# A change to a kernel

A Trainium2 kernel in Tile for eight cores. Each change is traced through the code before it is run; then its result is given, and at the end why.

## The inputs

From the reference program:

~~~python
kernel_name = 'mk_recurrent_d1_jaxref_r8_3e0b0f'
~~~

The reference program's inputs, by name, type and shape, before any split over the cores:

~~~text
L0_attn_x: bfloat16 [8, 512, 128]
L0_attn_Wq: bfloat16 [128, 128]
L0_attn_Wk: bfloat16 [128, 128]
L0_attn_Wv: bfloat16 [128, 128]
L0_attn_Wo: bfloat16 [128, 128]
L0_attn_compressibility: bfloat16 [16, 1, 1]
L0_attn_phase_threshold: bfloat16 [16, 1, 1]
L0_ffn_norm1_w: bfloat16 [128]
L0_ffn_norm2_w: bfloat16 [128]
L0_ffn_wq: bfloat16 [128, 128]
L0_ffn_wk: bfloat16 [128, 128]
L0_ffn_wv: bfloat16 [128, 128]
L0_ffn_wo: bfloat16 [128, 128]
L0_ffn_router_w: bfloat16 [128, 8]
L0_ffn_sh_gate: bfloat16 [128, 256]
L0_ffn_sh_up: bfloat16 [128, 256]
L0_ffn_sh_down: bfloat16 [256, 128]
L0_ffn_e_gate: bfloat16 [8, 128, 256]
L0_ffn_e_up: bfloat16 [8, 128, 256]
L0_ffn_e_down: bfloat16 [8, 256, 128]
~~~

## The kernel

This version passes the check below.

~~~python
import numpy as np
import ml_dtypes
import concourse.bass as bass
import concourse.tile as tile
from concourse import mybir
F32 = mybir.dt.float32
BF = mybir.dt.bfloat16
F16 = mybir.dt.float16
AF = mybir.ActivationFunctionType
OP = mybir.AluOpType
AX = mybir.AxisListType
RSQ8 = 8.0**-0.5
SHIFT = -141.0
LIM_MAX = 127000.0
LIM_MEAN = 1100.0
def input_shard_spec():
    return {"L0_attn_x": (("core_a", "core_b", "hbm"), None, None)}
def _consts():
    p = np.arange(128)
    ident = np.eye(128, dtype=np.float32)
    causal = (p[:, None] <= p[None, :]).astype(np.float32)
    oneB = np.stack([(p % 4 == 3) & (p % 32 < 8), SHIFT * (p % 32 == 3)], axis=1).astype(np.float32)
    maskA = (((p[:, None] % 32) // 16 == np.arange(2)[None, :]) & (p[:, None] % 16 < 8)).astype(np.float32)
    oneA = (((p[:, None] % 32) // 16 == np.arange(2)[None, :]) & (p[:, None] % 16 == 8)).astype(np.float32)
    iota = np.tile(np.arange(8, dtype=np.float32)[None, :], (128, 1))
    selA = np.zeros((16, 2, 128), np.float32)
    for g in range(2):
        for pp in range(128):
            selA[4 * (pp // 32) + 2 * g + (pp % 32) // 16, g, pp] = 1.0
    rowA = np.stack([p % 16 < 8, p % 16 == 8] * 2, axis=1)
    f32 = np.concatenate([oneB, maskA, oneA, iota, rowA, ident], axis=1).astype(np.float32)
    selE = np.zeros((8, 8, 128), np.float32)
    for e in range(8):
        selE[e, e, :] = 1.0
    hsel = (4 * (p // 32) + p % 4)[:, None] == np.arange(16)[None, :]
    bf = np.concatenate([ident, causal, causal, hsel], axis=1)
    b16 = ml_dtypes.bfloat16
    return f32, selA.reshape(16, 256), bf.astype(b16), selE.reshape(8, 1024).astype(b16)
def kernel(tc, ins, outs):
    nc = tc.nc
    out = outs[0]
    cf_np, sA_np, cb_np, sE_np = _consts()
    cf_d = nc.inline_tensor(cf_np, name="consts_f")
    sA_d = nc.inline_tensor(sA_np, name="consts_sa")
    cb_d = nc.inline_tensor(cb_np, name="consts_b")
    sE_d = nc.inline_tensor(sE_np, name="consts_se")
    I = {k[3:]: v[tuple(slice(None) for _ in v.shape)] for k, v in ins.items()}
    with (
        tc.sbuf_pool(name="cst", bufs=1) as cst,
        tc.sbuf_pool(name="wrk", bufs=2) as wrk,
        tc.psum_pool(name="pss", bufs=3) as pss,
        tc.psum_pool(name="psa", bufs=1) as psa,
    ):
        def sb(name, shape, dt=F32):
            return cst.tile(list(shape), dt, name=name)
        def ps2(dt=F32):
            return pss.tile([128, 2, 512 if dt == F32 else 1024], dt, tag="s", name="s")
        def bankof(tag, shape=(128, 512), dt=F32):
            return psa.tile(list(shape), dt, tag=tag, name=tag)
        x = sb("x", [128, 4, 128], BF)
        nc.sync.dma_start(out=x[:], in_=I["attn_x"][0].rearrange("(p t) d -> p t d", t=4))
        cb = sb("cb", cb_np.shape, BF)
        nc.scalar.dma_start(out=cb[:], in_=cb_d[:, :])
        wA = sb("wA", [128, 4, 128], BF)
        small = sb("small", [128, 4], BF)
        nc.scalar.dma_start(out=small[0:16, 2:3], in_=I["attn_compressibility"].rearrange("h a b -> h (a b)"))
        nc.sync.dma_start(out=wA[:, 0, :], in_=I["attn_Wq"][:, :])
        nc.scalar.dma_start(out=small[0:16, 3:4], in_=I["attn_phase_threshold"].rearrange("h a b -> h (a b)"))
        nc.sync.dma_start(out=wA[:, 1, :], in_=I["attn_Wk"][:, :])
        nc.scalar.preload_act_table_set("natural_log_exp_and_others")
        selA = sb("selA", [16, 256])
        nc.sync.dma_start(out=selA[:], in_=sA_d[:, :])
        cf = sb("cf", cf_np.shape)
        nc.sync.dma_start(out=cf[:], in_=cf_d[:, :])
        wB = sb("wB", [128, 4, 128], BF)
        nc.gpsimd.dma_start(out=wA[:, 2, :], in_=I["attn_Wv"][:, :])
        nc.gpsimd.dma_start(out=wB[:, 0, :], in_=I["ffn_wq"][:, :])
        nc.sync.dma_start(out=wB[:, 1, :], in_=I["ffn_wk"][:, :])
        nc.sync.dma_start(out=small[:, 0:1], in_=I["ffn_norm1_w"].unsqueeze(1))
        nc.sync.dma_start(out=wB[:, 2, :], in_=I["ffn_wv"][:, :])
        nc.sync.dma_start(out=wA[:, 3, :], in_=I["attn_Wo"][:, :])
        nc.sync.dma_start(out=wB[:, 3, :], in_=I["ffn_wo"][:, :])
        nc.sync.dma_start(out=small[:, 1:2], in_=I["ffn_norm2_w"].unsqueeze(1))
        rw = sb("rw", [128, 8], BF)
        nc.sync.dma_start(out=rw[:], in_=I["ffn_router_w"][:, :])
        selE = sb("selE", [8, 1024], BF)
        nc.sync.dma_start(out=selE[:], in_=sE_d[:, :])
        gw = sb("gw", [128, 9, 256], BF)
        uw = sb("uw", [128, 9, 256], BF)
        dw = sb("dw", [128, 9, 2, 128], BF)
        nc.sync.dma_start(out=gw[:, 8, :], in_=I["ffn_sh_gate"][:, :])
        nc.sync.dma_start(out=uw[:, 8, :], in_=I["ffn_sh_up"][:, :])
        nc.sync.dma_start(out=dw[:, 8], in_=I["ffn_sh_down"].rearrange("(f p) d -> p f d", p=128))
        oneB, qshift, maskA, oneA, iota = cf[:, 0:1], cf[:, 1:2], cf[:, 2:4], cf[:, 4:6], cf[:, 6:14]
        rowA, identf = cf[:, 14:18], cf[:, 18:146]
        identb, causal, hsel = cb[:, 0:128], cb[:, 128:384], cb[:, 384:400]
        mhalf = sb("mhalf", [128, 2])
        nc.gpsimd.memset(mhalf[:], -0.5)
        wqA = sb("wqA", [128, 2, 128], BF)
        wkA = sb("wkA", [128, 2, 128], BF)
        nc.gpsimd.memset(wqA[:].bitcast(F32), 0.0)
        nc.gpsimd.memset(wkA[:].bitcast(F32), 0.0)
        qkB = sb("qkB", [128, 2, 4, 512], BF)
        wqk = sb("wqk", [128, 2, 4, 8, 4], BF)
        vA = sb("vA", [128, 16, 2, 96], BF)
        vB = sb("vB", [128, 16, 2, 96], F16)
        for v in (vA, vB):
            nc.gpsimd.memset(v[:, :, :, 16:48].bitcast(F32), 0.0)
            for mh in range(2):
                nc.gpsimd.memset(v[:, :, mh, :].rearrange("p a (m c) -> p a m c", c=48)[:, :, :, 8:16], 1.0)
        prologue = tc.manual_schedule()
        prologue.__enter__()
        st = sb("st", [128, 4, 6])
        mv = sb("mv", [128, 4, 2])
        for t in range(4):
            nc.vector.bn_stats(st[:, t, :], x[:, t, :])
        for t in range(4):
            nc.vector.bn_aggr(mv[:, t, :], st[:, t, :])
        vv = sb("vv", [128, 2, 4])
        nc.vector.tensor_scalar(vv[:, 0, :], mv[:, :, 1], 1e-5, None, op0=OP.add)
        nc.vector.tensor_scalar(vv[:, 1, :], mv[:, :, 1], 1.0 + 1e-6, 1e-11, op0=OP.mult, op1=OP.add)
        lv, rr, sv = sb("lv", [128, 2, 4]), sb("rr", [128, 2, 4]), sb("sv", [16, 8])
        nc.scalar.activation(lv[:], vv[:], AF.Ln)
        nc.scalar.activation(sv[:, 0:1], small[0:16, 2:3], AF.Abs)
        nc.scalar.activation(rr[:], lv[:], AF.Exp, scale=-0.5)
        nc.scalar.activation(sv[:, 1:2], sv[:, 0:1], AF.Exp, scale=-1.0)
        nc.scalar.activation(sv[:, 2:3], sv[:, 1:2], AF.Ln, bias=1.0)
        rA, rB = rr[:, 0, :], rr[:, 1, :]
        xn = sb("xn", [128, 4, 128], BF)
        hn = sb("hn", [128, 4, 128])
        xn32 = sb("xn32", [128, 4, 128])
        def xn_op(t):
            nc.vector.tensor_scalar(xn[:, t, :], x[:, t, :], mv[:, t, 0:1], rA[:, t : t + 1], op0=OP.subtract, op1=OP.mult)
        xn_op(0)
        xn_op(1)
        nc.vector.tensor_scalar(sv[:, 3:4], small[0:16, 2:3], 0.0, 1e-6, op0=OP.max, op1=OP.add)
        nc.vector.tensor_tensor(sv[:, 4:5], sv[:, 2:3], sv[:, 3:4], op=OP.add)
        xn_op(2)
        nc.vector.reciprocal(sv[:, 5:6], sv[:, 4:5])
        xn_op(3)
        nc.vector.tensor_scalar(sv[:, 6:7], sv[:, 5:6], RSQ8, None, op0=OP.mult)
        nc.vector.scalar_tensor_tensor(sv[:, 7:8], small[0:16, 3:4], -1.0, sv[:, 5:6], op0=OP.mult, op1=OP.mult)
        for t in range(4):
            nc.vector.tensor_scalar(hn[:, t, :], x[:, t, :], mv[:, t, 0:1], rB[:, t : t + 1], op0=OP.subtract, op1=OP.mult)
        ptw = ps2(BF)
        for n in range(2):
            nc.tensor.transpose(ptw[:, 0, 128 * n : 128 * n + 128], wA[:, n, :], identb)
        for n, dst in enumerate((wqA, wkA)):
            src = ptw[:, 0, 128 * n : 128 * n + 128].rearrange("p (i g c) -> p g i c", i=4, g=2)
            for g in range(2):
                d = dst[:, g, :].rearrange("p (c s) -> p c s", s=16)[:, :, 0:8]
                nc.scalar.activation(d, src[:, g].rearrange("p i (b d) -> p i b d", b=2), AF.Copy)
        pxt = ps2(BF)
        for t in range(4):
            nc.tensor.transpose(pxt[:, 0, 128 * t : 128 * t + 128], xn[:, t, :], identb)
        xT = sb("xT", [128, 512], BF)
        nc.scalar.activation(xT[:].rearrange("c (p t) -> c t p", t=4), pxt[:, 0, 0:512].rearrange("c (t p) -> c t p", t=4), AF.Copy)
        psc = ps2()
        for g in range(2):
            nc.tensor.matmul(psc[:, 0, 2 * g : 2 * g + 2], lhsT=selA[:, 128 * g : 128 * g + 128], rhs=sv[:, 6:8], start=True, stop=True)
        sbA = sb("sbA", [128, 4])
        nc.vector.tensor_tensor(sbA[:], psc[:, 0, 0:4], rowA, op=OP.mult)
        nc.scalar.preload_act_table_set("sigmoid_and_others")
        nrm = sb("nrm", [128, 2])
        nc.gpsimd.tensor_copy(nrm[:, 0:1], small[:, 0:1])
        for n in range(2):
            nc.gpsimd.tensor_copy(wqk[:, n], wB[:, n, :].rearrange("p (i m d) -> p i d m", i=4, m=4))
        nc.gpsimd.tensor_copy(qkB[:, 0].rearrange("p m q -> p (m q)"), qshift.broadcast_to([128, 2048]))
        nc.gpsimd.tensor_copy(qkB[:, 1].rearrange("p m q -> p (m q)"), oneB.broadcast_to([128, 2048]))
        prologue.__exit__(None, None, None)
        qA = sb("qA", [128, 2, 512], BF)
        kA = sb("kA", [128, 4, 512], BF)
        def projA_k(g, b, pk):
            nc.vector.tensor_scalar(kA[:, 2 * g + b, :], pk[:], maskA[:, b : b + 1], oneA[:, b : b + 1], op0=OP.mult, op1=OP.add)
        def projA_k(g, b, pk):
            nc.vector.tensor_scalar(kA[:, 2 * g + b, :], pk, maskA[:, b : b + 1], oneA[:, b : b + 1], op0=OP.mult, op1=OP.add)
        def projA(g):
            pq = bankof("accB")[:]
            pk = ps2()[:, 0, :] if g == 0 else bankof("accA")[:]
            nc.tensor.matmul(pq, lhsT=wqA[:, g, :], rhs=xT[:], start=True, stop=True)
            nc.tensor.matmul(pk, lhsT=wkA[:, g, :], rhs=xT[:], start=True, stop=True)
            nc.vector.tensor_scalar(qA[:, g, :], pq, sbA[:, 2 * g : 2 * g + 1], sbA[:, 2 * g + 1 : 2 * g + 2], op0=OP.mult, op1=OP.add)
            if g == 0:
                nc.scalar.activation(kA[:, 0, :], pk, AF.Identity, bias=oneA[:, 0:1], scale=maskA[:, 0:1])
                return pk
            projA_k(g, 0, pk)
            projA_k(g, 1, pk)
        wvo = sb("wvo", [128, 2, 128], BF)
        hT = sb("hT", [128, 512], BF)
        hL = sb("hL", [128, 512], BF)
        qk2 = sb("qk2", [128, 2, 2, 512], BF)
        def wv_prep(tag):
            ptv = bankof(tag, (128, 1024), BF)
            for n in range(2):
                nc.tensor.transpose(ptv[:, 128 * n : 128 * n + 128], wA[:, 2 + n, :], identb)
            nc.vector.tensor_copy(wvo[:].rearrange("p n c -> p (n c)"), ptv[:, 0:256])
        def h_prep():
            pht = bankof("accA")
            for t in range(4):
                nc.tensor.transpose(pht[:, 128 * t : 128 * t + 128], hn[:, t, :], identf)
            nc.vector.tensor_scalar(hT[:], pht[:], nrm[:, 0:1], None, op0=OP.mult)
            nc.vector.scalar_tensor_tensor(hL[:], pht[:], nrm[:, 0:1], hT[:], op0=OP.mult, op1=OP.subtract)
        def vproj(dst, parts, w, tag):
            pv = bankof(tag)
            for t in range(4):
                for n, lhs in enumerate(parts):
                    nc.tensor.matmul(pv[:, 128 * t : 128 * t + 128], lhsT=lhs[:, 128 * t : 128 * t + 128], rhs=w, start=n == 0, stop=n == len(parts) - 1)
            src = pv[:].rearrange("p (a h m c) -> p a h m c", a=16, h=2, m=2)
            for mh in range(2):
                d = dst[:, :, mh, :].rearrange("p a (m c) -> p a m c", c=48)[:, :, :, 0:8]
                nc.vector.tensor_copy(d, src[:, :, mh])
        def projB(n, tag):
            pq = bankof(tag)
            w = wqk[:, n].rearrange("p i d m -> p (i d m)")
            nc.tensor.matmul(pq[:], lhsT=w, rhs=hT[:], start=True, stop=False)
            nc.tensor.matmul(pq[:], lhsT=w, rhs=hL[:], start=False, stop=True)
            if n == 0:
                nc.vector.tensor_copy(qk2[:, n, 0, :], pq[:])
            else:
                nc.vector.tensor_scalar(qk2[:, n, 0, :], pq[:], 1.0, 0.0, op0=OP.mult, op1=OP.add, accum_out=gd[:, 0:1])
            nc.gpsimd.tensor_tensor(sq[:, n, :], qk2[:, n, 0, :], qk2[:, n, 0, :], op=OP.mult)
            nc.vector.tensor_tensor(qk2[:, n, 1, :], pq[:], qk2[:, n, 0, :], op=OP.subtract)
            scr = tc.dram_tile([2, 128, 512], BF, name=f"scr{n}")
            nc.sync.dma_start(out=scr.rearrange("a p q -> p a q"), in_=qk2[:, n])
            scrs[n] = scr
        scrs = {}
        def spread():
            for n in range(2):
                for r, part in enumerate(((0, 0, 1), (0, 1, 0))[n]):
                    dst = qkB[:].rearrange("(j r) n m q -> j r n (m q)", r=4)[:, r, n]
                    nc.sync.dma_start(out=dst, in_=scrs[n][part].rearrange("(j m) q -> j (m q)", m=4))
        def expert_loads():
            for h in range(2):
                es = slice(4 * h, 4 * h + 4)
                nc.sync.dma_start(out=gw[:, es, :], in_=I["ffn_e_gate"][es].rearrange("e d f -> d e f"))
                nc.sync.dma_start(out=uw[:, es, :], in_=I["ffn_e_up"][es].rearrange("e d f -> d e f"))
                nc.sync.dma_start(
                    out=dw[:, es].rearrange("p e f d -> p (e f) d"),
                    in_=I["ffn_e_down"][es].rearrange("e (f p) d -> p (e f) d", p=128),
                )
        sq = sb("sq", [128, 2, 512], BF)
        gd = sb("gd", [128, 1])
        km = sb("km", [128, 1], BF)
        gh = sb("gh", [16, 8])
        flag = sb("flag", [1, 1], mybir.dt.int32)
        def guard_norms():
            nc.vector.scalar_tensor_tensor(km[:], gd[:], 512.0**-2, gd[:], op0=OP.mult, op1=OP.mult)
            pn, pm = ps2(), bankof("accB")
            for n in range(2):
                nc.tensor.matmul(pn[0:16, n, :], lhsT=hsel, rhs=sq[:, n, :], start=True, stop=True)
            nc.tensor.matmul(pm[0:16, 0:1], lhsT=hsel, rhs=km[:], start=True, stop=True)
            nc.vector.reduce_max(gh[:, 0:2], pn[0:16], axis=AX.X)
            nc.vector.scalar_tensor_tensor(gh[:, 2:3], pm[0:16, 0:1], LIM_MAX / LIM_MEAN, gh[:, 1:2], op0=OP.mult, op1=OP.max)
            nc.vector.tensor_tensor(gh[:, 3:4], gh[:, 2:3], gh[:, 0:1], op=OP.mult)
            nc.vector.tensor_scalar(gh[:, 4:5], gh[:, 3:4], LIM_MAX, None, op0=OP.is_gt)
        def guard_flag():
            pf = bankof("accB")
            nc.tensor.matmul(pf[0:1, 0:1], lhsT=gh[:, 4:5], rhs=gh[:, 4:5], start=True, stop=True)
            nc.vector.tensor_copy(flag[:], pf[0:1, 0:1])
        def guard():
            eng = (mybir.EngineType.PE, mybir.EngineType.DVE, mybir.EngineType.SP)
            bad = nc.values_load(flag[0:1, 0:1], engines=eng, min_val=0, max_val=16)
            with tc.If(bad > 0):
                Mx = sb("Mx", [128, 4, 4, 4])
                for m in range(4):
                    for qt in range(4):
                        for p in range(2):
                            ps = ps2()
                            for j in range(2):
                                r = slice(32 * (2 * p + j), 32 * (2 * p + j) + 32)
                                nc.tensor.matmul(ps[:, j, :], lhsT=qkB[r, 0, m, 128 * qt : 128 * qt + 128], rhs=qkB[r, 1, m, :], start=True, stop=True)
                            nc.vector.reduce_max(Mx[:, qt, m, 2 * p : 2 * p + 2], ps[:], axis=AX.X)
                Mb = sb("Mb", [128, 2, 4, 16], BF)
                mv_ = Mx[:].rearrange("p t m i -> p t (m i)")
                nc.vector.tensor_scalar(mv_, mv_, -1.0, SHIFT, op0=OP.mult, op1=OP.add)
                nc.vector.tensor_copy(Mb[:, 0], mv_)
                nc.vector.tensor_tensor(Mb[:, 1], mv_, Mb[:, 0], op=OP.subtract)
                Mt = sb("Mt", [16, 2, 512], BF)
                for n in range(2):
                    pt = ps2(BF)
                    for qt in range(4):
                        nc.tensor.transpose(pt[0:16, 0, 128 * qt : 128 * qt + 128], Mb[:, n, qt, :], identb)
                    nc.vector.tensor_copy(Mt[:, n, :], pt[0:16, 0, 0:512])
                for n in range(2):
                    for m in range(4):
                        nc.sync.dma_start(out=qkB[:].rearrange("(i s) n m q -> i s n m q", s=32)[:, 3 + 4 * n, 0, m, :], in_=Mt[4 * m : 4 * m + 4, n, :])
        acc = {}
        def bank(key, tag):
            if key not in acc:
                acc[key] = bankof(tag)
            return acc[key]
        def vsl(v, kt, i, m):
            return v[:, kt * 4 + i, m // 2, 32 * (m % 2) : 32 * (m % 2) + 32]
        def s_B(hf, m, kp, p):
            ps = ps2()
            for k in range(2):
                kt = 2 * kp + k
                for j in range(2):
                    i = 2 * p + j
                    r = slice(32 * i, 32 * i + 32)
                    nc.tensor.matmul(ps[:, j, 256 * k : 256 * k + 256], lhsT=qkB[r, 1, m, 128 * kt : 128 * kt + 128], rhs=qkB[r, 0, m, 256 * hf : 256 * hf + 256], start=True, stop=True)
            return ps
        def act_B(hf, m, kp, p, ps):
            P = wrk.tile([128, 2, 2, 256], BF, tag="PB", name="PB", bufs=6)
            nc.scalar.activation(P[:].rearrange("p a b c -> p (a b c)"), ps[:].rearrange("p a b -> p (a b)"), AF.Exp, scale=RSQ8)
            return P
        def av_B(hf, m, kp, Ps):
            X = bank(("B", hf), "accB")
            for k in range(2):
                kt = 2 * kp + k
                first, last = (m % 2 == 0 and kt == 0), (m % 2 == 1 and kt == 3)
                for i in range(4):
                    nc.tensor.matmul(X[32 * i : 32 * i + 32, 256 * (m // 2) : 256 * (m // 2) + 256], lhsT=vsl(vB, kt, i, m), rhs=Ps[i // 2][:, i % 2, k, :], start=first, stop=last, skip_group_check=True)
        A_N = (512, 512, 256)
        A_D = (128, 256, 128)
        A_P = (((0, 0, 0, 512),), ((3, 0, 384, 128), (1, 128, 128, 384)), ((2, 0, 256, 256),))
        def s_A(m, p, kind):
            ps = ps2()
            for kt, c, q0, nq in A_P[kind]:
                for j in range(2):
                    i = 2 * p + j
                    r = slice(32 * i, 32 * i + 32)
                    nc.tensor.matmul(ps[:, j, c : c + nq], lhsT=kA[r, m, 128 * kt : 128 * kt + 128], rhs=qA[r, m // 2, q0 : q0 + nq], start=True, stop=True)
            return ps
        def act_A(m, p, kind, ps):
            n = A_N[kind]
            T = wrk.tile([128, 2, 512], F32, tag="T", name="T", bufs=12)
            nc.scalar.activation(T[:, :, 0:n], ps[:, :, 0:n], AF.Sigmoid, scale=2.0)
            return T
        def dve_A(m, p, kind, T):
            n, nd = A_N[kind], A_D[kind]
            P = wrk.tile([128, 2, 512], BF, tag="PA", name="PA", bufs=12)
            nc.vector.scalar_tensor_tensor(P[:, :, 0:n], T[:, :, 0:n], -1.0, T[:, :, 0:n], op0=OP.add, op1=OP.mult)
            mk = causal[:, 0:nd].unsqueeze(1).broadcast_to([128, 2, nd])
            nc.gpsimd.tensor_tensor(P[:, :, 0:nd], P[:, :, 0:nd], mk, op=OP.mult)
            return P
        def av_A(m, p, kind, P):
            X = bank(("A", m // 2), "accA")
            for kt, c, q0, nq in A_P[kind]:
                first = m % 2 == 0 and kt == 0
                last = m % 2 == 1 and kt == 2
                for j in range(2):
                    i = 2 * p + j
                    nc.tensor.matmul(X[32 * i : 32 * i + 32, q0 : q0 + nq], lhsT=vsl(vA, kt, i, m), rhs=P[:, j, c : c + nq], start=first, stop=last, skip_group_check=True)
        ZA = sb("ZA", [128, 16, 32], F16)
        sA = sb("sA", [128, 512])
        def finish_A(mh):
            X = bank(("A", mh), "accA")
            TX = wrk.tile([128, 16, 2, 16], F32, tag="TX", name="TX", bufs=2)
            nc.vector.transpose(TX[:].rearrange("p a b c -> p (a b c)"), X[:])
            rd = wrk.tile([128, 16, 2], F32, tag="rd", name="rd", bufs=2)
            nc.vector.tensor_scalar(rd[:], TX[:, :, :, 8], -2.5e-7, None, op0=OP.add)
            nc.vector.reciprocal(rd[:], rd[:])
            zz = ZA[:].rearrange("p a (h m d) -> p a h m d", h=2, m=2)[:, :, mh]
            nc.vector.tensor_tensor(zz, TX[:, :, :, 0:8], rd[:].unsqueeze(3).broadcast_to([128, 16, 2, 8]), op=OP.mult)
        ctxA = sb("ctxA", [128, 512], F16)
        def ctx_A():
            nc.vector.transpose(ctxA[:], ZA[:].rearrange("p a b -> p (a b)"))
        def post_A():
            cv = ctxA[:].rearrange("c (p t) -> c t p", t=4)
            pa = ps2()
            for t in range(4):
                nc.tensor.matmul(pa[:, 0, 128 * t : 128 * t + 128], lhsT=cv[:, t, :], rhs=wvo[:, 1, :], start=True, stop=True)
            nc.scalar.activation(sA[:], pa[:, 0, :], AF.Copy)
        X2 = sb("X2", [128, 512])
        h2b = sb("h2b", [128, 512], BF)
        xe = sb("xe", [128, 8, 256], BF)
        cw = sb("cw", [128, 2, 8])
        def chain(hf):
            def pb(dt=F32):
                if hf == 0:
                    return ps2(dt)[:, 0, :]
                return bankof("accB", (128, 512) if dt == F32 else (128, 1024), dt)[:]
            def w(name, shape, dt=F32):
                return wrk.tile(list(shape), dt, tag=name, name=name, bufs=2)
            hs = slice(256 * hf, 256 * hf + 256)
            cs = [slice(256 * hf + 128 * t, 256 * hf + 128 * t + 128) for t in range(2)]
            ctx, X = w("ctxB", [128, 256], F16), bank(("B", hf), "accB")
            TX = w("TXB", [128, 2, 8, 2, 16])
            nc.vector.transpose(TX[:].rearrange("p h a b c -> p (h a b c)"), X[:])
            rd = w("rdB", [128, 2, 8, 2])
            nc.vector.reciprocal(rd[:], TX[:, :, :, :, 8])
            Z = w("ZB", [128, 8, 32], F16)
            for mh in range(2):
                zz = Z[:].rearrange("p a (h m d) -> p a h m d", h=2, m=2)[:, :, mh]
                nc.vector.tensor_tensor(zz, TX[:, mh, :, :, 0:8], rd[:, mh].unsqueeze(3).broadcast_to([128, 8, 2, 8]), op=OP.mult)
            nc.vector.transpose(ctx[:], Z[:].rearrange("p a b -> p (a b)"))
            yield
            px = pb()
            for t in range(2):
                nc.tensor.matmul(px[:, 128 * t : 128 * t + 128], lhsT=ctx[:, 128 * t : 128 * t + 128], rhs=wB[:, 3, :], start=True, stop=True)
            nc.vector.tensor_tensor(X2[:, hs], px[:, 0:256], xn32[:].rearrange("p t d -> p (t d)")[:, hs], op=OP.add)
            ms, junk, r2 = w("ms", [128, 2]), w("junk", [128, 256]), w("r2", [128, 2])
            for t in range(2):
                jt = junk[:, 128 * t : 128 * t + 128]
                if hf == 0:
                    nc.vector.scalar_tensor_tensor(jt, X2[:, cs[t]], 1.0 / 128, X2[:, cs[t]], op0=OP.mult, op1=OP.mult, accum_out=ms[:, t : t + 1])
                else:
                    nc.scalar.activation(jt, X2[:, cs[t]], AF.Square, scale=128.0**-0.5, accum_out=ms[:, t : t + 1])
            nc.vector.tensor_scalar(ms[:], ms[:], 1e-6, None, op0=OP.add)
            nc.gpsimd.tensor_tensor(r2[:], ms[:], mhalf[:], op=OP.pow)
            yield
            h2 = w("h2", [128, 256])
            for t in range(2):
                c = slice(128 * t, 128 * t + 128)
                if hf == 0:
                    nc.vector.tensor_scalar(h2[:, c], X2[:, cs[t]], r2[:, t : t + 1], None, op0=OP.mult)
                else:
                    nc.scalar.activation(h2[:, c], X2[:, cs[t]], AF.Copy, scale=r2[:, t : t + 1])
            yield
            ph2 = pb()
            for t in range(2):
                c = slice(128 * t, 128 * t + 128)
                nc.tensor.transpose(ph2[:, c], h2[:, c], identf)
            h2l = w("h2l", [128, 256], BF)
            if hf == 0:
                nc.vector.tensor_scalar(h2b[:, hs], ph2[:, 0:256], nrm[:, 1:2], None, op0=OP.mult)
            else:
                nc.scalar.activation(h2b[:, hs], ph2[:, 0:256], AF.Copy, scale=nrm[:, 1:2])
            nc.vector.scalar_tensor_tensor(h2l[:], ph2[:, 0:256], nrm[:, 1:2], h2b[:, hs], op0=OP.mult, op1=OP.subtract)
            yield
            pl = pb()[:, 0:16].rearrange("p (t e) -> p t e", t=2)
            for t in range(2):
                nc.tensor.matmul(pl[:, t, :], lhsT=h2b[:, cs[t]], rhs=rw[:], start=True, stop=False)
                nc.tensor.matmul(pl[:, t, :], lhsT=h2l[:, 128 * t : 128 * t + 128], rhs=rw[:], start=False, stop=True)
            lg, mx, ix = w("lg", [128, 2, 8]), w("mx", [128, 2, 8]), w("ix", [128, 2, 8], mybir.dt.uint32)
            nc.vector.tensor_copy(lg[:], pl)
            for t in range(2):
                nc.vector.max(mx[:, t, :], lg[:, t, :])
            ee, th = w("ee", [128, 2, 8]), w("th", [128, 2, 8])
            nc.vector.tensor_tensor(ee[:], mx[:], mx[:, :, 0:1].broadcast_to([128, 2, 8]), op=OP.subtract)
            yield
            nc.scalar.activation(th[:], ee[:], AF.Tanh, scale=0.5)
            for t in range(2):
                nc.vector.max_index(ix[:, t, :], mx[:, t, :], lg[:, t, :])
            ixf = w("ixf", [128, 2, 2])
            nc.vector.tensor_copy(ixf[:], ix[:, :, 0:2])
            oh = w("oh", [128, 2, 2, 8])
            io = iota.unsqueeze(1).broadcast_to([128, 2, 8])
            for k in range(2):
                nc.vector.tensor_tensor(oh[:, k], io, ixf[:, :, k : k + 1].broadcast_to([128, 2, 8]), op=OP.is_equal)
            yield
            om, sm, dd, u = w("om", [128, 2, 8]), w("sm", [128, 2]), w("dd", [128, 2]), w("u", [128, 2])
            nc.vector.tensor_scalar(om[:], th[:], -1.0, 1.0, op0=OP.mult, op1=OP.add)
            nc.vector.reciprocal(om[:], om[:])
            nc.vector.scalar_tensor_tensor(om[:], th[:], 1.0, om[:], op0=OP.add, op1=OP.mult)
            nc.vector.reduce_sum(sm[:], om[:], axis=AX.X)
            nc.vector.reciprocal(sm[:], sm[:])
            nc.vector.scalar_tensor_tensor(dd[:], om[:, :, 1], -1.0, sm[:], op0=OP.add, op1=OP.mult)
            yield
            nc.scalar.activation(u[:], dd[:], AF.Tanh, scale=-0.5)
            yield
            w12 = w("w12", [128, 2, 2])
            nc.vector.tensor_scalar(w12[:, :, 0], u[:], 0.5, 0.5, op0=OP.mult, op1=OP.add)
            nc.vector.tensor_scalar(w12[:, :, 1], u[:], -0.5, 0.5, op0=OP.mult, op1=OP.add)
            for k in range(2):
                nc.vector.tensor_tensor(oh[:, k], oh[:, k], w12[:, :, k : k + 1].broadcast_to([128, 2, 8]), op=OP.mult)
            if hf == 1:
                nc.vector.tensor_tensor(cw[:], oh[:, 0], oh[:, 1], op=OP.add)
                return
            cmb = w("cmb", [128, 2, 8], BF)
            nc.vector.tensor_tensor(cmb[:], oh[:, 0], oh[:, 1], op=OP.add)
            yield
            pct, cT = pb(BF), w("cT", [8, 256], BF)
            for t in range(2):
                nc.tensor.transpose(pct[0:8, 128 * t : 128 * t + 128], cmb[:, t, :], identb)
            nc.vector.tensor_copy(cT[:], pct[0:8, 0:256])
            for g in range(2):
                yield
                pc = ps2()
                for k in range(4):
                    e = 4 * g + k
                    nc.tensor.matmul(pc[:, k // 2, 256 * (k % 2) : 256 * (k % 2) + 256], lhsT=selE[:, 128 * e : 128 * e + 128], rhs=cT[:], start=True, stop=True)
                pcv = pc[:].rearrange("p a (b n) -> p (a b) n", b=2)
                nc.vector.tensor_tensor(xe[:, 4 * g : 4 * g + 4, :], pcv, h2b[:, hs].unsqueeze(1).broadcast_to([128, 4, 256]), op=OP.mult)
        every = [sb(f"every{h}", [128, 8, 256], BF) for h in range(2)]
        mine = [sb(f"mine{h}", [128, 256], BF) for h in range(2)]
        eorder = [8] + list(range(8))
        xf = x[:].rearrange("p t d -> p (t d)")
        ov = out.rearrange("r (p t) d -> p r t d", t=4)
        units = []
        for g in range(2):
            units += [("A", m, p, kind) for m in (2 * g, 2 * g + 1) for kind in range(3) for p in range(2)]
            units += [("B", g, m, kp, p) for m in range(4) for kp in range(2) for p in range(2)]
        with tc.manual_schedule():
            pk0 = projA(0)
            h_prep()
            projA_k(0, 1, pk0)
            todo = {}
            def at(step, f, *a):
                todo.setdefault(step, []).append((f, a))
            def pool_misc():
                nc.gpsimd.tensor_copy(nrm[:, 1:2], small[:, 1:2])
                for t in range(4):
                    nc.gpsimd.tensor_scalar(xn32[:, t, :], x[:, t, :], mv[:, t, 0:1], rA[:, t : t + 1], op0=OP.subtract, op1=OP.mult)
            ch = [chain(0), chain(1)]
            def step_chain(hf):
                next(ch[hf], None)
            def stt(n):
                state["P", n] = dve_A(*units[n][1:], state.pop(("T", n)))
            def flush_A(n0):
                for n in (n0, n0 + 1):
                    av_A(*units[n][1:], state.pop(("P", n)))
            at(-1, projB, 0, "accB")
            at(-1, lambda: s_of(2))
            at(-1, projB, 1, "accA")
            at(-1, spread)
            at(3, vproj, vB, (hT, hL), wB[:, 2, :], "accA")
            at(4, guard_norms)
            at(6, wv_prep, "accA")
            at(8, guard_flag)
            at(8, vproj, vA, (xT,), wvo[:, 0, :], "accA")
            at(9, guard)
            at(9, expert_loads)
            at(12, projA, 1)
            for k in range(12):
                at(8 + k, stt, k)
            at(0, pool_misc)
            for k, stp in enumerate((18, 19, 20, 21, 22, 24)):
                at(stp, flush_A, 2 * k)
            at(24, finish_A, 0)
            for stp in (29, 36, 39, 42, 44, 46, 47, 48, 49, 50, 51, 53):
                at(stp, step_chain, 0)
            for k in range(12):
                at(30 + k, stt, 28 + k)
            for k, stp in enumerate((42, 43, 44, 45, 46, 48)):
                at(stp, flush_A, 28 + 2 * k)
            at(49, finish_A, 1)
            at(52, ctx_A)
            state = {}
            def s_of(n):
                if n < len(units) and n not in state:
                    u = units[n]
                    state[n] = (s_A if u[0] == "A" else s_B)(*u[1:])
            s_of(0)
            s_of(1)
            for f, a in todo.pop(-1):
                f(*a)
            for n in range(len(units)):
                s_of(n + 2)
                u = units[n]
                if u[0] == "A":
                    state["T", n] = act_A(*u[1:], state.pop(n))
                else:
                    state["P", n] = act_B(*u[1:], state.pop(n))
                    if u[4]:
                        at(n + 1, av_B, *u[1:4], (state.pop(("P", n - 1)), state.pop(("P", n))))
                for f, a in sorted(todo.pop(n, []), key=lambda z: z[0] is not av_B):
                    f(*a)
            for k in sorted(todo):
                for f, a in todo[k]:
                    f(*a)
            with tc.collective(replica_groups=[list(range(8))], shared_outs=[every[0][:], every[1][:]], sems=2) as cc:
                def down(hf, py, hh, e, first, last):
                    for f in range(2):
                        for tt in range(2):
                            nc.tensor.matmul(py[:, 128 * tt : 128 * tt + 128], lhsT=hh[:, 256 * f + 128 * tt : 256 * f + 128 * tt + 128], rhs=dw[:, e, f, :], start=first and f == 0 and tt == 0, stop=last and f == 1, skip_group_check=True)
                def final(hf, fin):
                    hs = slice(256 * hf, 256 * hf + 256)
                    gg = wrk.tile([128, 256], F32, tag="gg", name="gg")
                    nc.scalar.activation(gg[:], fin[:], AF.Silu)
                    eng = (nc.gpsimd, nc.vector)[hf]
                    eng.tensor_tensor(gg[:], gg[:], sA[:, hs], op=OP.mult)
                    eng.tensor_tensor(mine[hf][:], gg[:], xf[:, hs], op=OP.add)
                    cc.remote_dma_broadcast_einops(every[hf][:], mine[hf][:], remote_sem=cc.sems[hf], repeat="R p f -> S p R f")
                fin = [wrk.tile([128, 256], F32, tag=f"fin{h}", name=f"fin{h}", bufs=1) for h in range(2)]
                def gu(k):
                    hf, n = divmod(k, 9)
                    e = eorder[n]
                    hs = slice(256 * hf, 256 * hf + 256)
                    pr = ps2()
                    pg, pu = pr[:, 0, :], pr[:, 1, :]
                    src = xe[:, e, :] if e < 8 and hf == 0 else h2b[:, hs]
                    for f in range(2):
                        nc.tensor.matmul(pg[:, 256 * f : 256 * f + 256], lhsT=gw[:, e, 128 * f : 128 * f + 128], rhs=h2b[:, hs], start=True, stop=True)
                    for f in range(2):
                        nc.tensor.matmul(pu[:, 256 * f : 256 * f + 256], lhsT=uw[:, e, 128 * f : 128 * f + 128], rhs=src, start=True, stop=True)
                    sg = wrk.tile([128, 512], BF, tag="sg", name="sg", bufs=4)
                    nc.scalar.activation(sg[:], pg, AF.Silu)
                    return pu, sg
                def mul(pu, sg):
                    hh = wrk.tile([128, 512], BF, tag="hh", name="hh", bufs=4)
                    nc.vector.tensor_tensor(hh[:], pu, sg[:], op=OP.mult)
                    return hh
                py0 = bankof("accA")
                def dn(k, hh):
                    hf, n = divmod(k, 9)
                    e = eorder[n]
                    if hf == 0:
                        down(0, py0, hh, e, n == 0, n == 8)
                        if n == 8:
                            nc.vector.tensor_tensor(fin[0][:], py0[:, 0:256], X2[:, 0:256], op=OP.add)
                            final(0, fin[0])
                        return
                    py = bankof("accB" if n % 2 == 0 else "accA")
                    down(1, py, hh, e, True, True)
                    if n == 0:
                        nc.vector.tensor_tensor(fin[1][:], py[:, 0:256], X2[:, 256:512], op=OP.add)
                    elif n in (1, 3, 5, 7):
                        ys = wrk.tile([128, 256], F32, tag="ys", name="ys", bufs=3)
                        for t in range(2):
                            nc.scalar.activation(ys[:, 128 * t : 128 * t + 128], py[:, 128 * t : 128 * t + 128], AF.Copy, scale=cw[:, t, e : e + 1])
                        if n == 1:
                            nc.gpsimd.tensor_copy(fin1b[:], ys[:])
                        else:
                            nc.gpsimd.tensor_tensor(fin1b[:], fin1b[:], ys[:], op=OP.add)
                    else:
                        for t in range(2):
                            c = slice(128 * t, 128 * t + 128)
                            nc.vector.scalar_tensor_tensor(fin[1][:, c], py[:, c], cw[:, t, e : e + 1], fin[1][:, c], op0=OP.mult, op1=OP.add)
                        if n == 8:
                            nc.vector.tensor_tensor(fin[1][:], fin[1][:], fin1b[:], op=OP.add)
                            final(1, fin[1])
                fin1b = wrk.tile([128, 256], F32, tag="fin1b", name="fin1b", bufs=1)
                step_chain(1)
                chain_at = {1: 1, 2: 1, 4: 1, 5: 1, 6: 1, 7: 1, 8: 1, 9: 1}
                live, hhs = {}, {}
                for k in range(18 + 2):
                    if k < 18:
                        live[k] = gu(k)
                    if 0 <= k - 2 < 18:
                        dn(k - 2, hhs.pop(k - 2))
                    for _ in range(chain_at.get(k, 0)):
                        step_chain(1)
                    if k == 4:
                        post_A()
                    if k < 18:
                        hhs[k] = mul(*live.pop(k))
                for hf in range(2):
                    cc.wait_inc(cc.sems[hf], 16, acquire=[every[hf][:]])
                    for q in range(2):
                        (nc.sync, nc.scalar)[q].dma_start(out=ov[:, 4 * q : 4 * q + 4, 2 * hf : 2 * hf + 2, :], in_=every[hf][:, 4 * q : 4 * q + 4, :].rearrange("p r (t d) -> p r t d", t=2))
~~~

## The check

Each version is built for the chip and then run in the instruction-level simulator with its race detector on. The run must end, and the outputs must be finite and agree with the reference within bounds. A version can fail by a data race, a semaphore race, a deadlock, NaN or inf, wrong values, a read of memory that it has not written, or a refusal by the build. The simulator fills memory that was never written with NaN and refuses most reads of bytes that still belong to an earlier tile. Tile gives a tile its slot at its first write; tiles of one tag take their slots in the order in which the code first writes them, while other ready work may be reordered; a deadlock over slots is found when the kernel is built.

## Change 1, to the kernel above

~~~diff
--- before.py
+++ after.py
@@ -18,7 +18,7 @@
 def _consts():
     p = np.arange(128)
     ident = np.eye(128, dtype=np.float32)
-    causal = (p[:, None] <= p[None, :]).astype(np.float32)
+    causal = np.where(p[:, None] <= p[None, :], 0.0, -1e30).astype(np.float32)
     oneB = np.stack([(p % 4 == 3) & (p % 32 < 8), SHIFT * (p % 32 == 3)], axis=1).astype(np.float32)
     maskA = (((p[:, None] % 32) // 16 == np.arange(2)[None, :]) & (p[:, None] % 16 < 8)).astype(np.float32)
     oneA = (((p[:, None] % 32) // 16 == np.arange(2)[None, :]) & (p[:, None] % 16 == 8)).astype(np.float32)
@@ -160,7 +160,7 @@
             nc.tensor.matmul(psc[:, 0, 2 * g : 2 * g + 2], lhsT=selA[:, 128 * g : 128 * g + 128], rhs=sv[:, 6:8], start=True, stop=True)
         sbA = sb("sbA", [128, 4])
         nc.vector.tensor_tensor(sbA[:], psc[:, 0, 0:4], rowA, op=OP.mult)
-        nc.scalar.preload_act_table_set("sigmoid_and_others")
+        nc.scalar.preload_act_table_set("exp_and_others")
         nrm = sb("nrm", [128, 2])
         nc.gpsimd.tensor_copy(nrm[:, 0:1], small[:, 0:1])
         for n in range(2):
@@ -320,19 +320,25 @@
                 for j in range(2):
                     i = 2 * p + j
                     r = slice(32 * i, 32 * i + 32)
-                    nc.tensor.matmul(ps[:, j, c : c + nq], lhsT=kA[r, m, 128 * kt : 128 * kt + 128], rhs=qA[r, m // 2, q0 : q0 + nq], start=True, stop=True)
+                    nc.tensor.matmul(ps[:, j, c : c + nq], lhsT=kA[r, m, 128 * kt : 128 * kt + 128], rhs=qA[r, m // 2, q0 : q0 + nq], start=True, stop=False, skip_group_check=True)
+            nd = A_D[kind]
+            for j in range(2):
+                nc.tensor.matmul(ps[:, j, 0:nd], lhsT=identb, rhs=causal[:, 0:nd], start=False, stop=True, skip_group_check=True)
             return ps
         def act_A(m, p, kind, ps):
             n = A_N[kind]
-            T = wrk.tile([128, 2, 512], F32, tag="T", name="T", bufs=12)
-            nc.scalar.activation(T[:, :, 0:n], ps[:, :, 0:n], AF.Sigmoid, scale=2.0)
+            T = wrk.tile([128, 2, 512], F32, tag="T", name="T", bufs=8)
+            nc.scalar.activation(T[:, :, 0:n], ps[:, :, 0:n], AF.Tanh)
             return T
-        def dve_A(m, p, kind, T):
-            n, nd = A_N[kind], A_D[kind]
+        def pool_A(kind, T):
+            n = A_N[kind]
+            T1 = wrk.tile([128, 2, 512], F32, tag="T1", name="T1", bufs=4)
+            nc.gpsimd.tensor_scalar(T1[:, :, 0:n], T[:, :, 0:n], 1.0, None, op0=OP.add)
+            return T, T1
+        def dve_A(m, p, kind, TT):
+            n, (T, T1) = A_N[kind], TT
             P = wrk.tile([128, 2, 512], BF, tag="PA", name="PA", bufs=12)
-            nc.vector.scalar_tensor_tensor(P[:, :, 0:n], T[:, :, 0:n], -1.0, T[:, :, 0:n], op0=OP.add, op1=OP.mult)
-            mk = causal[:, 0:nd].unsqueeze(1).broadcast_to([128, 2, nd])
-            nc.gpsimd.tensor_tensor(P[:, :, 0:nd], P[:, :, 0:nd], mk, op=OP.mult)
+            nc.vector.scalar_tensor_tensor(P[:, :, 0:n], T[:, :, 0:n], -1.0, T1[:, :, 0:n], op0=OP.add, op1=OP.mult)
             return P
         def av_A(m, p, kind, P):
             X = bank(("A", m // 2), "accA")
@@ -349,7 +355,7 @@
             TX = wrk.tile([128, 16, 2, 16], F32, tag="TX", name="TX", bufs=2)
             nc.vector.transpose(TX[:].rearrange("p a b c -> p (a b c)"), X[:])
             rd = wrk.tile([128, 16, 2], F32, tag="rd", name="rd", bufs=2)
-            nc.vector.tensor_scalar(rd[:], TX[:, :, :, 8], -2.5e-7, None, op0=OP.add)
+            nc.vector.tensor_scalar(rd[:], TX[:, :, :, 8], -1e-6, None, op0=OP.add)
             nc.vector.reciprocal(rd[:], rd[:])
             zz = ZA[:].rearrange("p a (h m d) -> p a h m d", h=2, m=2)[:, :, mh]
             nc.vector.tensor_tensor(zz, TX[:, :, :, 0:8], rd[:].unsqueeze(3).broadcast_to([128, 16, 2, 8]), op=OP.mult)
@@ -496,6 +502,8 @@
             ch = [chain(0), chain(1)]
             def step_chain(hf):
                 next(ch[hf], None)
+            def plus(n):
+                state["T", n] = pool_A(units[n][3], state["T", n])
             def stt(n):
                 state["P", n] = dve_A(*units[n][1:], state.pop(("T", n)))
             def flush_A(n0):
@@ -514,7 +522,8 @@
             at(9, expert_loads)
             at(12, projA, 1)
             for k in range(12):
-                at(8 + k, stt, k)
+                at(4 + k, plus, k)
+                at(6 + k, stt, k)
             at(0, pool_misc)
             for k, stp in enumerate((18, 19, 20, 21, 22, 24)):
                 at(stp, flush_A, 2 * k)
@@ -522,6 +531,7 @@
             for stp in (29, 36, 39, 42, 44, 46, 47, 48, 49, 50, 51, 53):
                 at(stp, step_chain, 0)
             for k in range(12):
+                at(28 + k, plus, 28 + k)
                 at(30 + k, stt, 28 + k)
             for k, stp in enumerate((42, 43, 44, 45, 46, 48)):
                 at(stp, flush_A, 28 + 2 * k)
~~~

### Trace

1. The hunks in order.
 - `_consts`: `causal` becomes 0 / -1e30. It sits twice in `cb` (bf16), columns 128:384.
 - Prologue: the preloaded table set is now `exp_and_others`.
 - `s_A`: the score matmuls get `stop=False`. A mask matmul per `j` is added into `ps[:, j, 0:nd]` (tag "s", two banks per tile).
 - `act_A`: Tanh replaces Sigmoid, and T drops from 12 to 8 buffers.
 - New `pool_A` with tag "T1", 4 buffers. `dve_A` reads T and T1, and the GpSimd mask multiply is gone.
 - `finish_A`: the constant goes from -2.5e-7 to -1e-6.
 - Schedule: new `plus`; `plus` runs at 4+k and 28+k; the first `stt` moves from 8+k to 6+k.

2. Constants. -1e30 fits bf16's range. In `lhsT=identb, rhs=causal[:, 0:nd]` the output is sum over k of ident[k,p]·causal[k,q] = causal[p,q]. Every product off the diagonal is a zero, since -1e30 is finite, so no NaN arises. Partition p is the key and column q the query, the same orientation the removed multiply used. `hsel` still lies at 384:400. `causal` has no other reader in the code.

3. Algebra. The old value was (s-1)s with s = sigmoid(2x), which is -(1-tanh²)/4. The new value is (t-1)(t+1) = -(1-t²), four times larger. The constant -1e-6 is four times -2.5e-7, so the ratio in `finish_A` is preserved. A masked element has t = -1, T1 = 0 and P = 0. The mask therefore works through the tanh, provided the scores plus mask arrive intact in PSUM.

4. Table set. The Trainium skill's ScalarE page lists tanh among the members of `exp_and_others`, next to exp. The interleaved A and B activations can use one set, and loads for other functions are inserted by the compiler. No wrong value is shown here.

5. Space. T was 12 × 4 KiB = 48 KiB per partition. Now T is 8 × 4 = 32 KiB and T1 is 4 × 4 = 16 KiB, again 48 KiB. Space is unchanged.

6. Slots and names. `units` has 12 A, 16 B, 12 A, 16 B, so the second A group is 28 to 39.
 - T: unit 8's Tanh is written at step 8 and needs the slot of T0, whose last reader `stt(0)` is issued at step 6. Unit 11 needs T3, released by `stt(3)` at step 9.
 - T1: `plus(4)` at step 8 needs the slot read by `stt(0)` at step 6. `plus(11)` at step 15 needs `stt(7)` at step 13.
 - PA: 12 tiles are written at steps 6 to 17, and the flushes run at 18 to 24. The second group's first P comes at step 30, after them.
 - Names: `plus(0)` at step 4 finds ("T", 0) set at step 0. `plus(28)` at step 28 runs after `act_A` of that step, since the todo list follows it. At step 6 `plus(2)` and `stt(0)` touch different units.
 No slot cycle appears.

7. Legality of the new operands. `pool_A` has GpSimd reading and writing SBUF only. `dve_A` reads two SBUF tensors that both start at partition 0, so no quadrant mismatch arises. The mask matmul has K = 128, M = 128, N = 128 or 256, and its output stays in one bank. Tile waits cover act → plus → stt.

8. Could the mask matmul collide with the row-tiled score matmuls in its bank? It uses all four row groups, including the one the score matmul of the same bank used. The risk the skill's PSUM page describes is for different row tiles of one tiling mode. A full-array matmul shares the row group with the earlier one, and matmuls are stated to start and complete in program order. No conflict follows.

9. Do the has-written bits allow the added accumulation? `ps2()` in fp32 is [128, 2, 512], so `ps[:, j, :]` is exactly one 2 KiB bank.
 - Kind 0, `((0, 0, 0, 512),)`: one score matmul with `start=True` sets bits on columns 0:512. The mask with `start=False` on 0:128 finds them set and adds.
 - Kind 2, `((2, 0, 256, 256),)`: one score matmul sets 0:256, and the mask on 0:128 adds.
 - Kind 1, `((3, 0, 384, 128), (1, 128, 128, 384))`: two score matmuls per bank. Followed for j = 0: kt = 3 with `start=True` writes columns 0:128 and sets their bits. Then kt = 1 with `start=True` writes columns 128:512.

10. The Trainium skill's PSUM page states that a start-flagged matmul clears the bits, though not the data, of the whole 2 KiB bank across the quadrants it writes. Each score matmul has M = 128, so all four quadrants are written. After kt = 1, bits 0:128 are clear and 128:512 are set. While nothing accumulated, in the old code, this did no harm: the data of columns 0:128 stayed and was read. Now `ps[:, j, 0:nd]` with nd = 256 and `start=False` follows. Columns 128:256 add the mask to kt = 1's scores, which is right. Columns 0:128 have clear bits, so the mask overwrites kt = 3's scores.

11. Consequence. `skip_group_check=True` on these matmuls keeps the group check from objecting, and the hardware raises no error for this. For kind 1 columns 0:128, the activation sees 0 on the allowed elements and -1e30 elsewhere. Allowed elements become tanh(0) = 0, so P = (-1)(1) = -1; masked ones become 0. All finite. Queries 384 to 511 thus give keys 384 to 511 the uniform weight 1 in place of 1 - tanh², for every head and both p values.

12. Does it reach the output? `av_A` takes c = 0, nq = 128 with kt = 3 into columns 384:512 of X. `finish_A` normalizes by the sum, then `post_A` gives `sA`, which multiplies the gate in `final`. A quarter of the queries have wrong weights on their diagonal block. Query 384 has one such key among 385; query 511 has 128 of 512. The error would vanish only if the scores were near zero. The input draw is not printed. The compressibility scale and threshold bias in `sbA` make general scores nonzero, so a visible error is expected.

13. Precision elsewhere: t + 1 near t = -1 loses low bits, an absolute error near 1e-7. The old form lost the same near s = 1. This is minor beside step 11.

14. Ranking. No build refusal, deadlock, race or NaN was found. The fault that holds on every schedule is the overwritten kt = 3 score block of kind 1, through the second start flag in the bank. The forecast is finite but wrong values; the remaining doubt is only whether the tolerance could absorb them.

Verdict before the run: it gives wrong values (chance of passing: 6 in 100).

### Result

The version deadlocked.

~~~text
concourse.bass_interp.DeadlockException: Deadlock detected!
Tile T_621 (needed by I-622, InstActivation from kernel.py::331) is waiting for a slot of tag 'T' (without tag= or offset=, a tile's tag is its name) of pool 'wrk' (bufs=8); all of that tag's slots are held by T_329, T_347, T_366, T_377, T_394, T_405, T_426, T_610.
Tile T1_625 (needed by I-626, InstTensorScalarPtr from kernel.py::336) is waiting for a slot of tag 'T1' (without tag= or offset=, a tile's tag is its name) of pool 'wrk' (bufs=4); all of that tag's slots are held by T1_398, T1_419, T1_603, T1_614.
Tile s_442 (needed by I-440, BassTileConditionalBlock from kernel.py::263) is waiting for a slot of tag 's' (without tag= or offset=, a tile's tag is its name) of pool 'pss' (bufs=3); only 1 of that tag's slots is held (by s_421), but this control-flow block can't start until as many are free as its body uses.
If the tiles on a line above must be live at the same time, raise bufs= for their tag or give some of them another tag.
Core 0, ins I-595, InstDMACopy from kernel.py::235 deadlocked waiting for instruction I-440, BassTileConditionalBlock from kernel.py::263 to start in instruction I-595
Core 0, ins I-596, InstDMACopy from kernel.py::236 deadlocked waiting for instruction I-595, InstDMACopy from kernel.py::235 to start in instruction I-596
Core 0, ins I-597, InstDMACopy from kernel.py::237 deadlocked waiting for instruction I-596, InstDMACopy from kernel.py::236 to start in instruction I-597
Core 0, ins I-598, InstDMACopy from kernel.py::235 deadlocked waiting for instruction I-597, InstDMACopy from kernel.py::237 to start in instruction I-598
Core 0, ins I-599, InstDMACopy from kernel.py::236 deadlocked waiting for instruction I-598, InstDMACopy from kernel.py::235 to start in instruction I-599
Core 0, ins I-600, InstDMACopy from kernel.py::237 deadlocked waiting for instruction I-599, InstDMACopy from kernel.py::236 to start in instruction I-600
[cut]
~~~

## Trying a fix

Eight T slots hold T3 to T10, so `T_621` is unit 11's and waits for `stt(3)`; `T1_625`, from `plus(7)`, waits for it too. At step 9 the todo list runs `guard` before `stt(3)`. The `If` uses DVE and needs slots of tag s; `s_421`, unit 11's scores, is freed only by unit 11's Tanh. Hence block, Tanh, `stt(3)`, block: a cycle. Twelve T buffers had hidden it; `bufs=8` with `at(6 + k, stt, k)` set it off. The listed DMAs queue behind the block; the rest is cut. `stt(3)` must precede `guard`; starting `stt` a step earlier adds no space. The start flag on kind 1's second score matmul, found in steps 9 to 11, also needs mending: only the piece at c = 0 may clear the bits.

~~~diff
--- before.py
+++ after.py
@@ -321,5 +321,5 @@
                     i = 2 * p + j
                     r = slice(32 * i, 32 * i + 32)
-                    nc.tensor.matmul(ps[:, j, c : c + nq], lhsT=kA[r, m, 128 * kt : 128 * kt + 128], rhs=qA[r, m // 2, q0 : q0 + nq], start=True, stop=False, skip_group_check=True)
+                    nc.tensor.matmul(ps[:, j, c : c + nq], lhsT=kA[r, m, 128 * kt : 128 * kt + 128], rhs=qA[r, m // 2, q0 : q0 + nq], start=c == 0, stop=False, skip_group_check=True)
             nd = A_D[kind]
             for j in range(2):
@@ -524,5 +524,5 @@
             for k in range(12):
                 at(4 + k, plus, k)
-                at(6 + k, stt, k)
+                at(5 + k, stt, k)
             at(0, pool_misc)
             for k, stp in enumerate((18, 19, 20, 21, 22, 24)):
~~~

`stt(3)` now runs at step 8, after `plus(3)` at step 7, so units 10 and 11 get T slots and free their score tiles before the block. PA still has 12 tiles for 12 units, and no space is added. In kind 1 the kt = 1 scores meet clear bits and overwrite, the kt = 3 bits stay set, and the mask adds to both. The remaining risk is the tolerance: t + 1 near t = -1 loses low bits that the sigmoid form kept. Chance of passing: 83 in 100.

The patched version passed the check.

The pass confirms that the build no longer deadlocks and that the values, run in the simulator and not on a chip, stay within bounds. The patch cures the slot cycle. It narrows the gap between `plus` and `stt` from two steps to one for the first twelve units and keeps the change. Registering `at(9, guard)` after the `stt` loop would also put `stt(3)` first. The `start=c == 0` hunk rests on the code, as no run tested it alone.

## Why change 1 failed

Under `manual_schedule` each engine keeps the code's order, and the message gives the block's rule: it cannot start until as many "s" slots are free as its body uses. Here one held slot of three was enough to stop it, so a score tile issued before `guard` must be read without help from anything behind `guard` on an engine that the block uses. In the passing kernel, `bufs=12` held units 0 to 11 at once, so their activations reused no T slot.

The second rule is in the Trainium skill's PSUM page: a start flag clears the written bits of the whole bank in the quadrants it writes, and a later matmul without it overwrites where the bit is clear. Before the change nothing accumulated onto kind 1's two pieces, so a second start flag did no harm.

On a chip. The build stops while the instructions are being ordered, so no program exists and nothing reaches a chip.

The trace in hindsight. Step 6 went wrong. It wrote "Unit 11 needs T3, released by `stt(3)` at step 9" and closed with "No slot cycle appears", comparing step numbers only. It did not ask what precedes `stt(3)` within step 9.

The printed lines showed it: `at(9, guard)` comes before the loop adding `stt`, `guard` uses `ps2()` and DVE inside `tc.If`, and `s_of(n + 2)` has already issued unit 11's score. No step visited `guard`. Step 5 checked the cut only as bytes, and the "deadlock" part of step 14's "No build refusal, deadlock, race or NaN was found" fell with step 6.

Steps 9 to 12, on the second start flag, agree with the skill's PSUM page. The failing version's build stopped before that fault could show. The patched version mends it and keeps the mask matmuls; its pass agrees with those steps but does not prove them.

To carry over. When a change cuts `bufs` of a tag under `manual_schedule`, find for each reused slot the instruction that frees it, and check whether a `tc.If` stands before it on the same engine while waiting for slots, of whatever tag, whose reader needs that reused slot. When a matmul is added to accumulate in a bank, check that no start flag in the same bank and quadrants came after the matmul that wrote its columns.
